# A change to a kernel

A Trainium2 kernel in Tile for eight cores. Each change is traced through the code before it is run; then its result is given, and at the end why.

## The inputs

From the reference program:

~~~python
kernel_name = 'mk_adj_resnorm_d1_adj_r2_4fe635'
_drawn_inputs = setup_float32
def setup_float32(seed: int=0):
    np.random.seed(seed)
    _w = jnp.asarray
    def _rec_inputs():
        import jax
        import jax.numpy as jnp
        _gk = jax.random.key(0)
        x = 7.22e-05 + 1 * jax.random.normal(jax.random.fold_in(_gk, 1), (32, 256, 256), jnp.float32)
        _a = jax.random.bernoulli(jax.random.fold_in(_gk, 2), 0.0625, (32, 256, 256))
        _a = jnp.logical_or(_a, jnp.swapaxes(_a, -1, -2))
        _a = jnp.logical_or(_a, jnp.eye(256, dtype=bool))
        _af = _a.astype(jnp.float32)
        _af = _af * jax.random.uniform(jax.random.fold_in(_gk, 3), (32, 256, 256), jnp.float32, 0.05, 1)
        adj = _af
        return (x, adj)
    x, adj = _rec_inputs()
    def _L0_gnn_setup():
        import jax, jax.numpy as jnp
        import numpy as np
        EMBED_DIM = 256
        NUM_HEADS = 8
        HEAD_DIM = EMBED_DIM // NUM_HEADS
        SCALE = HEAD_DIM ** (-0.5)
        B, S = (16, 512)
        key = jax.random.key(0)
        ks = jax.random.split(key, 12)
        init = lambda k, shape: jax.random.normal(k, shape, dtype=jnp.float32) * EMBED_DIM ** (-0.5)
        return {'x': jax.random.normal(ks[0], (B, S, EMBED_DIM), dtype=jnp.float32), 'adj_matrix': jax.random.uniform(ks[1], (B, S, S), dtype=jnp.float32), 'bond_matrix': jax.random.uniform(ks[2], (B, S, S), dtype=jnp.float32), 'Wq': init(ks[3], (EMBED_DIM, EMBED_DIM)), 'bq': jnp.zeros((EMBED_DIM,), jnp.float32), 'Wk': init(ks[4], (EMBED_DIM, EMBED_DIM)), 'bk': jnp.zeros((EMBED_DIM,), jnp.float32), 'Wv': init(ks[5], (EMBED_DIM, EMBED_DIM)), 'bv': jnp.zeros((EMBED_DIM,), jnp.float32), 'Wo': init(ks[6], (EMBED_DIM, EMBED_DIM)), 'bo': jnp.zeros((EMBED_DIM,), jnp.float32), 'seq_len': S}
    _L0_gnn_all = _L0_gnn_setup()
    _L0_gnn_in = {k: v for k, v in _L0_gnn_all.items() if k in ('Wq', 'bq', 'Wk', 'bk', 'Wv', 'bv', 'Wo', 'bo')}
    del _L0_gnn_all
    return {'x': x, 'adj': adj, 'L0_gnn_Wq': _L0_gnn_in['Wq'], 'L0_gnn_bq': _L0_gnn_in['bq'], 'L0_gnn_Wk': _L0_gnn_in['Wk'], 'L0_gnn_bk': _L0_gnn_in['bk'], 'L0_gnn_Wv': _L0_gnn_in['Wv'], 'L0_gnn_bv': _L0_gnn_in['bv'], 'L0_gnn_Wo': _L0_gnn_in['Wo'], 'L0_gnn_bo': _L0_gnn_in['bo']}
def setup_float32(seed=0):
    import zlib
    import numpy as np
    out = dict(_drawn_inputs(seed))
    spreads = {'L0_gnn_bq': (0.0, 0.457),
     'L0_gnn_bk': (0.0, 0.57),
     'L0_gnn_bv': (0.0, 0.1),
     'L0_gnn_bo': (0.0, 0.1)}
    factors = {}
    for name, (base, spread) in spreads.items():
        noise = np.random.default_rng([zlib.crc32(name.encode()), seed]).standard_normal(out[name].shape)
        drawn = base * np.exp(spread * noise) if base else spread * noise
        out[name] = jnp.asarray(drawn.astype(out[name].dtype))
    for name, factor in factors.items():
        out[name] = (out[name] * factor).astype(out[name].dtype)
    return out
def setup_inputs():
    return {k: jnp.asarray(v).astype(jnp.bfloat16) for k, v in setup_float32(0).items()}
~~~

## The kernel

This version passes the check below.

~~~python
from contextlib import ExitStack
from concourse import bass, mybir
from concourse.kernels.custom_comms.mesh import tile_mesh_allgather_device
from concourse.masks import make_identity
from concourse.replica_groups import (
    CoreAddress,
    get_dma_mask_from_physical,
    logical_to_physical_core_id,
)
BF16 = mybir.dt.bfloat16
F32 = mybir.dt.float32
AF = mybir.ActivationFunctionType
ALU = mybir.AluOpType
AX = mybir.AxisListType
POOL = mybir.EngineType.Pool
SP = mybir.EngineType.SP
B, S, E, H, D = 4, 256, 256, 8, 32
EPS = 1e-5
SCALE2 = 2.0 * D ** -0.5
CHIP = [list(range(8))]
SUM_FLOOR, SUM_CEIL = 1e-30, 1e30
CORES = ("core_a", "core_b", "hbm")
PLAN = """
Tw1 S01 cTw1:D S00 QK01 Q1 M01 eQK01:A S02 K1 M00 X01 S03 PBV eQ1:A V0 eK1:A M02 cBVP:A M03 S10 X02
QP1 X00 M10 cV0:A X03:m eQP1:A S13 QP0 S12 M13 M12 KP0 eKP0:D eQP0:A S11 X10 KP1 PV0 M11 eKP1:A V1
S20 X13:m N0 S22 WO cV1:A M20 T0 V2 cWO:A cT0:D PB X11:A cBO2:A cV2:A S21 M22 X12 X20 PV1 S23 V3 X22
R0 M21 C0 S31 X21:m st00:A N1 rs00:G M23 cV3:D T1 PV20 st01:A ev00:D ev01:A cT1:D X23:A R1 rs01:G C1
y00:A S30 N20 sh00 y01:A st10:A sh01 ev11:A T20 M31 cT20:A M30 ev10:A st11:A R20 PV21 C20 N21 st20:A
X31:m rs10:G S32 M32 S33 T21 R21 R31 X30 PV30 y10:G sh10 rs11:G ev20:A X32 y11:G M33a cT21:D sh11
C21 M33b R30 rc30 X33a cn30 rs20:G CA X33b st21:D rs21:A rca y20:G T30 CBa CB sh20 cT30:D ev21:D C30
cna ev30:D rcb cnb y21:A st30:A T31a rs30:A cT31a:D T31b cT31b:D C31a sh21 C31b y30:D st31:A sh30
rs31:A ev31:A y31:A sh31
"""
def input_shard_spec():
    return {"x": (CORES, None, None), "adj": (CORES, None, None)}
def route_to_rank0(arm):
    rank = arm.logical % 8
    me = logical_to_physical_core_id(arm.logical, 0)
    dst = logical_to_physical_core_id(arm.logical - rank, 0)
    to = CoreAddress.from_physical(dst)
    return rank, to.pnc, to.rid, get_dma_mask_from_physical(me, dst)
def arrivals_at_rank0(arm):
    dst = logical_to_physical_core_id(arm.logical, 0)
    return sum(
        get_dma_mask_from_physical(logical_to_physical_core_id(arm.logical + r, 0), dst).bit_count()
        for r in range(1, 8)
    )
def kernel(tc, ins, outs):
    nc = tc.nc
    x, adj, out = ins["x"], ins["adj"], outs[0]
    L = B - 1
    HALVED = (2, 3)
    with (
        tc.sbuf_pool(name="const", bufs=1) as const,
        tc.sbuf_pool(name="work", bufs=2) as work,
        tc.psum_pool(name="ps_s", bufs=2) as ps_s,
        tc.psum_pool(name="ps_m", bufs=3) as ps_m,
        tc.psum_pool(name="ps_c", bufs=1) as ps_c,
    ):
        wn = {k: const.tile([128, 2, E], BF16, name=f"wn_{k}") for k in "qko"}
        wTall = const.tile([128, 4, 2, E], BF16, name="wTall")
        wT = {k: wTall[:, i] for i, k in enumerate("qkvo")}
        bias = const.tile([128, 4, 2], BF16, name="bias")
        bvp = const.tile([128, 2], BF16, name="bvp")
        bo2 = const.tile([128, E], BF16, name="bo2")
        ones = const.tile([128, 128], BF16, name="ones")
        half = const.tile([128, 2], F32, name="half")
        eps = const.tile([128, 1], F32, name="eps")
        ident = const.tile([128, 128], BF16, name="ident")
        wop = const.tile([128, 2, E], BF16, name="wop")
        perm = const.tile([128, 2, 4, 2, D], BF16, name="perm")
        cent = const.tile([128, 2, E], BF16, name="cent")
        warm = const.tile([128, 256], BF16, name="warm")
        xT, aT = [
            [const.tile([128, 2, S], BF16, name=f"{n}T{b}")[:] for b in range(2)] for n in "xa"
        ]
        x23T, a23T = [const.tile([128, 2, 2 * S], BF16, name=f"{n}T23") for n in "xa"]
        for i in range(2):
            xT.append(x23T[:, :, i * S : (i + 1) * S])
            aT.append(a23T[:, :, i * S : (i + 1) * S])
        qk2 = [[const.tile([128, 2, S], BF16, name=f"qk23_{i}{g}") for g in range(2)] for i in range(2)]
        qk0 = [const.tile([128, S], BF16, name=f"qk0{i}") for i in range(2)]
        qk01 = const.tile([128, 2, S], BF16, name="qk01")
        qk1 = [const.tile([128, 2, S], BF16, name=f"qk1{i}") for i in range(2)]
        qT, kT = (
            [[qk0[i][:], qk01[:, i]], [qk1[i][:, g] for g in range(2)]]
            + [[qk2[i][g][:, n] for g in range(2)] for n in range(2)]
            for i in range(2)
        )
        va = [const.tile([128, 2, H, D + 1], BF16, name=f"va{b}") for b in range(B)]
        rall = const.tile([128, B, 2, H], F32, name="rall")
        yh = {(b, j): const.tile([128, E], BF16, name=f"yh{b}{j}") for b in range(B) for j in range(2)}
        landh = {(b, j): const.tile([128, 7, E], BF16, name=f"landh{b}{j}") for b in range(B) for j in range(2)}
        landings = [t[:] for t in landh.values()]
        safe = const.tile([128, 2], F32, name="safe")
        all_safe = const.tile([128, 8, 2], F32, name="all_safe")
        total = const.tile([128, 1], F32, name="total")
        verdict = const.tile([128, 1], mybir.dt.int32, name="verdict")
        ones32 = const.tile([128, 128], F32, name="ones32")
        ys = const.tile([128, B, 2, E], BF16, name="ys")
        every = const.tile([128, 8, B * 2 * E], BF16, name="every")
        def load_T(dst, src):
            nc.sync.dma_start_transpose(out=dst, in_=src)
        def load_w(k):
            nc.sync.dma_start(
                out=wn[k][:], in_=ins[f"L0_gnn_W{k}"][:, :].rearrange("(g p) e -> p g e", p=128)
            )
        def load_bias(i):
            src = ins[f"L0_gnn_b{'qkvo'[i]}"]
            nc.gpsimd.dma_start(out=bias[:, i], in_=src[:].rearrange("(g p) -> p g", p=128))
        nc.vector.memset(warm[:], 0.0)
        nc.scalar.preload_act_table_set("natural_log_exp_and_others")
        load_w("q")
        load_w("k")
        load_T(xT[0], x[0])
        load_T(aT[0], adj[0])
        load_T(xT[1], x[1])
        load_w("o")
        load_T(x23T[:], x[2:4].rearrange("b s e -> (b s) e"))
        load_T(wT["v"], ins["L0_gnn_Wv"][:, :])
        load_T(aT[1], adj[1])
        load_T(a23T[:], adj[2:4].rearrange("b s e -> (b s) e"))
        order = ExitStack()
        order.enter_context(tc.manual_schedule(engines={POOL}))
        make_identity(nc, ident[:])
        for i in range(4):
            load_bias(i)
        nc.vector.memset(ones[:], 1.0)
        nc.vector.memset(bo2[:], 0.0)
        nc.gpsimd.memset(half[:], -0.5)
        nc.gpsimd.memset(eps[:], EPS)
        for b in range(B):
            nc.gpsimd.memset(va[b][:, :, :, D : D + 1], 1.0)
        nc.gpsimd.memset(cent[:], -1.0 / E)
        for g in range(2):
            nc.gpsimd.tensor_scalar(
                cent[:, g, g * 128 : (g + 1) * 128], ident[:], -1.0 / E, None, op0=ALU.add
            )
        for g in range(2):
            nc.gpsimd.tensor_copy(
                wop[:, g].rearrange("p (r G d) -> p r G d", G=2, d=D),
                wn["o"][:, g].rearrange("p (G r d) -> p r G d", G=2, d=D),
            )
        nc.gpsimd.memset(ones32[:], 1.0)
        nc.gpsimd.memset(safe[:], 0.0)
        nc.gpsimd.memset(perm[:], 0.0)
        for g in range(2):
            nc.gpsimd.tensor_copy(perm[:, g, :, g], ident[:].rearrange("p (r d) -> p r d", d=D))
        def act_copy(o, i):
            nc.scalar.activation(o, i, AF.Copy)
        def dve_copy(o, i):
            nc.vector.tensor_copy(o, i)
        def transposes(p, src):
            for ec in range(2):
                for j in range(2):
                    nc.tensor.transpose(
                        p[:, ec, j * 128 : (j + 1) * 128], src[:, j, ec * 128 : (ec + 1) * 128], ident[:]
                    )
        def transpose_mm4(src):
            p = ps_m.tile([128, 2, 256], BF16, name="pt4", tag="m")
            transposes(p, src)
            return p
        def transpose4(dst, src, copy):
            copy(dst, transpose_mm4(src)[:])
        def transpose_w_mm(ks, g):
            p = ps_m.tile([128, len(ks), 2, 128], BF16, name="ptw", tag="m")
            for n, k in enumerate(ks):
                for ec in range(2):
                    nc.tensor.transpose(p[:, n, ec], wn[k][:, g, ec * 128 : (ec + 1) * 128], ident[:])
            return p
        def transpose_w_copy(ks, g, p, copy):
            i = "qkvo".index(ks[0])
            copy(wTall[:, i : i + len(ks), :, g * 128 : (g + 1) * 128], p[:])
        def transpose_w(ks, g, copy):
            transpose_w_copy(ks, g, transpose_w_mm(ks, g), copy)
        def proj_mm(which, b, g, p):
            for ec in range(2):
                nc.tensor.matmul(
                    p, wT[which][:, ec, g * 128 : (g + 1) * 128], xT[b][:, ec], start=ec == 0, stop=ec == 1
                )
        def biased_evac(dst, p, b, eng):
            if eng == "act":
                for n in range(2):
                    nc.scalar.activation(dst[:, n], p[:, n], AF.Identity, bias=b[:, n : n + 1])
            else:
                nc.vector.tensor_tensor(dst, p, b.unsqueeze(2).to_broadcast([128, 2, S]), op=ALU.add)
        def proj_qk_mm(which, b):
            p = ps_m.tile([128, 2, S], F32, name="pq", tag="m")
            for g in range(2):
                proj_mm(which, b, g, p[:, g])
            return p
        def proj_q0k0():
            pq = ps_m.tile([128, S], F32, name="pq0", tag="m")
            dummies(pq[:], 2)
            proj_mm("q", 0, 0, pq[:])
            pk = [
                ps_c.tile([128, 128], F32, name="pk0", tag="c"),
                ps_m.tile([128, 128], F32, name="pk1", tag="m"),
            ]
            cols = [slice(kc * 128, (kc + 1) * 128) for kc in range(2)]
            for p, c in zip(pk, cols):
                for ec in range(2):
                    nc.tensor.matmul(
                        p[:], wT["k"][:, ec, 0:128], xT[0][:, ec, c], start=ec == 0, stop=ec == 1
                    )
            nc.scalar.activation(qT[0][0], pq[:], AF.Identity, bias=bias[:, 0, 0:1])
            nc.vector.tensor_scalar(kT[0][0][:, cols[0]], pk[0][:], bias[:, 1, 0:1], None, op0=ALU.add)
            nc.scalar.activation(kT[0][0][:, cols[1]], pk[1][:], AF.Identity, bias=bias[:, 1, 0:1])
        def proj_qk_group_mm(b, g):
            p = ps_m.tile([128, 2, S], F32, name="pqk", tag="m")
            for i, k in enumerate("qk"):
                proj_mm(k, b, g, p[:, i])
            return p
        def proj_pair_mm(which, g):
            p = ps_m.tile([128, 2 * S], F32, name="pq2", tag="m")
            for ec in range(2):
                nc.tensor.matmul(
                    p[:], wT[which][:, ec, g * 128 : (g + 1) * 128], x23T[:, ec],
                    start=ec == 0, stop=ec == 1,
                )
            return p
        def proj_pair_evac(which, g, p, eng):
            i = "qk".index(which)
            dst, bp = qk2[i][g][:].rearrange("p b q -> p (b q)"), bias[:, i, g : g + 1]
            if eng == "act":
                nc.scalar.activation(dst, p[:], AF.Identity, bias=bp)
            else:
                nc.vector.tensor_scalar(dst, p[:], bp, None, op0=ALU.add)
        def proj_v_mm(b):
            p = ps_m.tile([128, 2, H, D], F32, name="pv", tag="m")
            for kc in range(2):
                for ec in range(2):
                    nc.tensor.matmul(
                        p[:, kc], xT[b][:, ec, kc * 128 : (kc + 1) * 128], wT["v"][:, ec],
                        start=ec == 0, stop=ec == 1,
                    )
            return p
        def prep_out_mm():
            p = ps_m.tile([128, 2, E], F32, name="pw", tag="m")
            for a in range(2):
                for g in range(2):
                    nc.tensor.matmul(
                        p[:, a], wop[:, g, a * 128 : (a + 1) * 128], cent[:, g], start=g == 0, stop=g == 1
                    )
            return p
        def prep_bias_rows_mm():
            p = ps_m.tile([128, 2], F32, name="pbv", tag="m")
            for a in range(2):
                for g in range(2):
                    nc.tensor.matmul(
                        p[:, a : a + 1], perm[:, g, 2 * a : 2 * a + 2].rearrange("p r G d -> p (r G d)"),
                        bias[:, 2, g : g + 1], start=g == 0, stop=g == 1,
                    )
            return p
        def prep_bias_mm():
            p = ps_m.tile([1, E], F32, name="pb", tag="m")
            for a in range(2):
                nc.tensor.matmul(p[:], bvp[:, a : a + 1], wT["o"][:, a], start=a == 0, stop=False)
            for g in range(2):
                nc.tensor.matmul(p[:], bias[:, 3, g : g + 1], cent[:, g], start=False, stop=g == 1)
            return p
        def unit_mm(b, u):
            if b not in HALVED:
                s = ps_s.tile([128, 2, 2, S], F32, name="s", tag="s")
                for kc in range(2):
                    for hh in range(2):
                        g, r = divmod(2 * u + hh, 4)
                        rw = slice(32 * r, 32 * r + 32)
                        nc.tensor.matmul(
                            s[:, hh, kc], kT[b][g][rw, kc * 128 : (kc + 1) * 128], qT[b][g][rw, :],
                            start=True, stop=True,
                        )
                return s
            j, a = divmod(u, 2)
            s = ps_s.tile([128, 2, 2, 2, 128], F32, name="s2", tag="s")
            for g in range(2):
                for kc in range(2):
                    for rr in range(2):
                        r = 2 * a + rr
                        rw = slice(32 * r, 32 * r + 32)
                        nc.tensor.matmul(
                            s[:, rr, g, kc], kT[b][g][rw, kc * 128 : (kc + 1) * 128],
                            qT[b][g][rw, j * 128 : (j + 1) * 128], start=True, stop=True,
                        )
            return s
        def parts(b, u):
            n = 2 if (b, u) == (L, 3) else 4
            return [slice(i, i + n) for i in range(0, 4, n)]
        def unit_mult(b, u, s, m, pieces):
            if b not in HALVED:
                nc.vector.tensor_tensor(
                    m, s[:], aT[b].unsqueeze(1).to_broadcast([128, 2, 2, S]), op=ALU.mult
                )
                return
            j, a = divmod(u, 2)
            for i in (parts(b, u)[k] for k in pieces):
                n = i.stop - i.start
                nc.vector.tensor_tensor(
                    m[:, i], s[:].rearrange("p r g k q -> p (r g) k q")[:, i],
                    aT[b][:, :, j * 128 : (j + 1) * 128].unsqueeze(1).to_broadcast([128, n, 2, 128]),
                    op=ALU.mult,
                )
        def unit_exp(b, u, m, pT, pieces):
            if b not in HALVED:
                nc.scalar.activation(pT[:, 2 * u : 2 * u + 2], m, AF.Exp, scale=SCALE2)
                return
            j, a = divmod(u, 2)
            for i in (parts(b, u)[k] for k in pieces):
                nc.scalar.activation(
                    pT[:, j, 4 * a + i.start : 4 * a + i.stop], m[:, i], AF.Exp, scale=SCALE2
                )
        def pv_tile(alt=False, n=H):
            if alt:
                return ps_m.tile([128, n, D + 1], F32, name="cm", tag="m")
            return ps_c.tile([128, n, D + 1], F32, name="c", tag="c")
        def flat(c):
            return c[:].rearrange("p h d -> p (h d)")[:, 0 : 32 * c.shape[1]]
        def pv_mm(b, j, pT, c, rows, base=0):
            for r in rows:
                for g in range(2):
                    h = 4 * g + r
                    for kc in range(2):
                        if b in HALVED:
                            lhs = pT[:, j, 2 * r + g, kc]
                        else:
                            lhs = pT[:, h, kc, j * 128 : (j + 1) * 128]
                        nc.tensor.matmul(
                            c[:, 2 * r + g - base], lhs, va[b][:, kc, h], start=kc == 0, stop=kc == 1
                        )
        def sums(bj, c, base):
            return rall[:, bj[0], bj[1], base : base + c.shape[1]].unsqueeze(2)
        def recip(bj, c, base=0):
            nc.vector.reciprocal(sums(bj, c, base), c[:, :, D : D + 1])
        def scale_heads(bj, c, o, base=0):
            nc.vector.tensor_tensor(
                o.rearrange("p (h d) -> p h d", d=D), c[:, :, 0:D],
                sums(bj, c, base).to_broadcast([128, c.shape[1], D]), op=ALU.mult,
            )
        def pv_norm(b, js, cs, outs, base=0):
            for j, c in zip(js, cs):
                recip((b, j), c, base)
            for j, c, o in zip(js, cs, outs):
                scale_heads((b, j), c, o, base)
        def ctx_T_mm(cns, blocks):
            pt = ps_m.tile([128, len(blocks), 128 * len(cns)], BF16, name="pt", tag="m")
            for i, cn in enumerate(cns):
                for k, a in enumerate(blocks):
                    nc.tensor.transpose(
                        pt[:, k, i * 128 : (i + 1) * 128], cn[:, a * 128 : (a + 1) * 128], ident[:]
                    )
            return pt
        def ctx_T_copy(pt, copy):
            cT = work.tile(list(pt.shape), BF16, name="cT", tag="cT", bufs=4)
            copy(cT[:], pt[:])
            return cT
        def ctx_T(cns, blocks, copy):
            return ctx_T_copy(ctx_T_mm(cns, blocks), copy)
        def dummies(dst, n):
            for _ in range(n):
                nc.tensor.matmul(dst, warm[:, 0:128], warm[:, 0 : dst.shape[1]], start=True, stop=True)
        def out_res(b, js, pool="m", dummy=0):
            if pool == "s":
                o = ps_s.tile([128, 4, E], F32, name="ol", tag="s")[:, 0 : len(js)]
            elif pool == "c":
                o = ps_c.tile([128, len(js), E], F32, name="oc", tag="c")
            else:
                o = ps_m.tile([128, len(js), E], F32, name="o", tag="m")
            dummies(o[:, 0], dummy)
            for i, j in enumerate(js):
                for ec in range(2):
                    nc.tensor.matmul(
                        o[:, i], xT[b][:, ec, j * 128 : (j + 1) * 128], cent[:, ec],
                        start=i + ec == 0, stop=False,
                    )
                nc.tensor.matmul(o[:, i], ones[:], bo2[:], start=False, stop=False)
            return o
        def out_ctx(o, cT, blocks=(0, 1), last=True):
            n = o.shape[1]
            for i in range(n):
                for k, a in enumerate(blocks):
                    nc.tensor.matmul(
                        o[:, i], cT[:, k, i * 128 : (i + 1) * 128], wT["o"][:, a],
                        start=False, stop=last and k == len(blocks) - 1 and i == n - 1,
                    )
        def stats_act(o):
            n = o.shape[1]
            sq = work.tile([128, E], F32, name="sqa", tag="sqa")
            ss = work.tile([128, n], F32, name="ssa", tag="ssa", bufs=4)
            for j in range(n):
                nc.scalar.activation(sq[:], o[:, j], AF.Square, accum_out=ss[:, j : j + 1])
            return ss
        def rstd_act(ss, scale):
            nc.scalar.activation(ss, ss, AF.Ln, scale=scale, bias=eps[:])
            nc.scalar.activation(ss, ss, AF.Exp, scale=-0.5)
        def count_safe():
            r = rall[:].rearrange("p b j h -> p (b j h)")
            lim = work.tile([128, B * 2 * H], F32, name="lim")
            ok = work.tile([128, B * 2 * H], F32, name="ok")
            nc.vector.tensor_scalar(lim[:], r, 1.0 / SUM_CEIL, 1.0 / SUM_FLOOR, op0=ALU.max, op1=ALU.min)
            nc.vector.tensor_tensor(ok[:], lim[:], r, op=ALU.is_equal)
            nc.vector.reduce_sum(safe[:, 0:1], ok[:], axis=AX.X)
        def load_verdict():
            p = ps_c.tile([128, 16], F32, name="pf", tag="c")
            nc.tensor.matmul(p[:], ones32[:], all_safe[:].rearrange("p r f -> p (r f)"), start=True, stop=True)
            nc.vector.reduce_sum(total[:], p[:], axis=AX.X)
            nc.vector.tensor_copy(verdict[:], total[:])
            return nc.values_load(verdict[0:1, 0:1])
        def attend_with_max(b):
            xs = work.tile([128, 2, E], BF16, name="xs", bufs=1)
            adjs = work.tile([128, 2, S], BF16, name="adjs", bufs=1)
            for t, src in ((xs, x), (adjs, adj)):
                nc.gpsimd.dma_start(out=t[:], in_=src[bass.ds(b, 1)].rearrange("b (j p) e -> p (b j) e", p=128))
            xT = work.tile([128, 2, S], BF16, name="xTx", bufs=1)
            transpose4(xT[:], xs, dve_copy)
            qk = [work.tile([128, 2, S], BF16, name=f"qkx{i}", bufs=1) for i in range(2)]
            vx = work.tile([128, 2, H, D + 1], BF16, name="vx", bufs=1)
            for i in range(2):
                for g in range(2):
                    p = ps_m.tile([128, S], F32, name="px", tag="m")
                    for ec in range(2):
                        nc.tensor.matmul(
                            p[:], wTall[:, i, ec, g * 128 : (g + 1) * 128], xT[:, ec], start=ec == 0, stop=ec == 1
                        )
                    nc.vector.tensor_scalar(qk[i][:, g], p[:], bias[:, i, g : g + 1], None, op0=ALU.add)
            p = ps_m.tile([128, 2, H, D], F32, name="pvx", tag="m")
            for kc in range(2):
                for ec in range(2):
                    nc.tensor.matmul(
                        p[:, kc], xT[:, ec, kc * 128 : (kc + 1) * 128], wT["v"][:, ec], start=ec == 0, stop=ec == 1
                    )
            dve_copy(vx[:, :, :, 0:D], p[:])
            nc.gpsimd.memset(vx[:, :, :, D : D + 1], 1.0)
            for j in range(2):
                c = ps_c.tile([128, H, D + 1], F32, name="cx", tag="c")
                for a in range(2):
                    s = ps_s.tile([128, 4, S], F32, name="sx", tag="s")
                    for n in range(4):
                        r, g = 2 * a + n // 2, n % 2
                        rw = slice(32 * r, 32 * r + 32)
                        nc.tensor.matmul(
                            s[:, n], qk[0][rw, g, j * 128 : (j + 1) * 128], qk[1][rw, g], start=True, stop=True
                        )
                    z = work.tile([128, 4, S], F32, name="zx", bufs=1)
                    top = work.tile([128, 4], F32, name="top", bufs=1)
                    e = work.tile([128, 4, S], BF16, name="ex", bufs=1)
                    nc.vector.tensor_tensor(
                        z[:], s[:], adjs[:, j].unsqueeze(1).to_broadcast([128, 4, S]), op=ALU.mult
                    )
                    nc.vector.reduce_max(top[:], z[:], axis=AX.X)
                    nc.vector.tensor_tensor(
                        z[:], z[:], top[:].unsqueeze(2).to_broadcast([128, 4, S]), op=ALU.subtract
                    )
                    nc.scalar.activation(e[:], z[:], AF.Exp, scale=SCALE2)
                    pt = ps_m.tile([128, 4, 2, 128], BF16, name="ptx", tag="m")
                    for n in range(4):
                        for kc in range(2):
                            nc.tensor.transpose(pt[:, n, kc], e[:, n, kc * 128 : (kc + 1) * 128], ident[:])
                    et = work.tile([128, 4, 2, 128], BF16, name="etx", bufs=1)
                    dve_copy(et[:], pt[:])
                    for n in range(4):
                        r, g = 2 * a + n // 2, n % 2
                        for kc in range(2):
                            nc.tensor.matmul(
                                c[:, 4 * a + n], et[:, n, kc], vx[:, kc, 4 * g + r], start=kc == 0, stop=kc == 1
                            )
                rs = work.tile([128, H, 1], F32, name="rsx", bufs=1)
                cn = work.tile([128, E], BF16, name="cnx", bufs=1)
                nc.vector.reciprocal(rs[:], c[:, :, D : D + 1])
                nc.vector.tensor_tensor(
                    cn[:].rearrange("p (h d) -> p h d", d=D), c[:, :, 0:D], rs[:].to_broadcast([128, H, D]),
                    op=ALU.mult,
                )
                cT = ctx_T([cn[:]], (0, 1), dve_copy)
                o = ps_m.tile([128, 1, E], F32, name="ox", tag="m")
                for ec in range(2):
                    nc.tensor.matmul(
                        o[:, 0], xT[:, ec, j * 128 : (j + 1) * 128], cent[:, ec], start=ec == 0, stop=False
                    )
                nc.tensor.matmul(o[:, 0], ones[:], bo2[:], start=False, stop=False)
                out_ctx(o, cT)
                ss = stats_act(o)
                rstd_act(ss[:], 1.0 / E)
                nc.scalar.activation(
                    ys[:, bass.ds(b, 1), j].rearrange("p b e -> p (b e)"), o[:, 0], AF.Copy, scale=ss[:]
                )
        def redo_with_max():
            with tc.For_i(0, B, 1) as b:
                attend_with_max(b)
            tile_mesh_allgather_device(
                tc, every[:], ys[:].rearrange("p b j e -> p (b j e)"),
                "R p f -> S p R f", replica_groups=CHIP,
            )
            nc.gpsimd.dma_start(
                out=out.rearrange("(r b) (j p) e -> p r (b j) e", b=B, p=128),
                in_=every[:].rearrange("p r (n e) -> p r n e", e=E),
            )
        with tc.collective(replica_groups=CHIP, shared_outs=[*landings, all_safe[:]], sems=17) as cc:
            ships, sent = [], []
            out_bj = out.rearrange("(r b) (j p) e -> b j p r e", b=B, p=128)
            def ship(src, mine, landing, theirs):
                sem = len(ships)
                sent.append((cc.sems[8 + sem], src))
                for arm in tc.SwitchCoreId([POOL, SP], n=128):
                    rank, pnc, rid, mask = route_to_rank0(arm)
                    if rank:
                        cc.remote_dma(
                            landing[:, rank - 1], src, remote_sem=cc.sems[sem],
                            pid=pnc, routing_id=rid, dma_engine_mask=mask,
                            local_sem=cc.sems[8 + sem],
                        )
                        if sem == 7:
                            for done, buf in sent:
                                cc.wait_inc(
                                    done, mask.bit_count(), acquire_for_writing=[buf], block_collective=True
                                )
                    else:
                        if not ships:
                            cc.wait_entry_barrier(synchronizes=landings)
                        nc.sync.dma_start(out=mine, in_=src)
                        cc.wait_inc(cc.sems[sem], arrivals_at_rank0(arm), acquire=[landing[:]])
                        for dst, part in theirs:
                            nc.sync.dma_start(out=dst, in_=part)
                ships.append(1)
            def ship_half(b, j):
                ship(
                    yh[b, j][:], out[b, j * 128 : (j + 1) * 128], landh[b, j],
                    [(out_bj[b, j][:, 1:8], landh[b, j][:])],
                )
            pTs = {}
            s_t, m_t = {}, {}
            t = {}
            cn = {
                (b, j): const.tile([128, E], BF16, name=f"cn{b}{j}") for b in range(B) for j in range(2)
            }
            def scores(b, u):
                s_t[b, u] = unit_mm(b, u)
            def masked(b, u, pieces=(0,)):
                if b not in pTs:
                    shape = [128, 2, H, 2, 128] if b in HALVED else [128, H, 2, S]
                    pTs[b] = work.tile(shape, BF16, name="pT", tag="pT")
                if (b, u) not in m_t:
                    pair = (b, u & ~1) in PAIRS
                    n, k = (8, 4) if pair else (4, 2)
                    shape = [128, n, 2, 128] if b in HALVED else [128, k, 2, S]
                    m = work.tile(shape, BF16, name="m", tag=f"m{n}", bufs=6 if pair else 2)
                    if pair:
                        m_t[b, u & ~1, "pair"] = m[:]
                        for i in range(2):
                            m_t[b, (u & ~1) + i] = m[:, i * n // 2 if b in HALVED else i * k // 2 :][
                                :, 0 : n // 2 if b in HALVED else k // 2
                            ]
                    else:
                        m_t[b, u] = m[:]
                unit_mult(b, u, s_t[b, u], m_t[b, u], pieces)
            def weights(b, u, pieces=(0,)):
                unit_exp(b, u, m_t[b, u], pTs[b], pieces)
            def weigh(b, u):
                if (b, u & ~1) not in PAIRS:
                    weights(b, u)
                elif u % 2:
                    dst = pTs[b][:, u // 2] if b in HALVED else pTs[b][:, 2 * u - 2 : 2 * u + 2]
                    nc.scalar.activation(dst, m_t[b, u & ~1, "pair"], AF.Exp, scale=SCALE2)
            def full_pv(b):
                t["PV", b] = [pv_tile(), pv_tile(alt=True)]
                for rows in ((0, 1), (2, 3)):
                    for j in range(2):
                        pv_mm(b, j, pTs[b], t["PV", b][j], rows)
            def full_norm(b):
                pv_norm(b, range(2), t["PV", b], [cn[b, j][:] for j in range(2)])
            def half_pv(b, j, alt=False, dummy=0):
                c = t["PV", b, j] = pv_tile(alt)
                dummies(flat(c), dummy)
                pv_mm(b, j, pTs[b], c, range(4))
            def quarter_pv(rows, base, dummy):
                c = t["PV", base] = pv_tile(alt=True, n=4)
                dummies(flat(c), dummy)
                pv_mm(L, 1, pTs[L], c, rows, base=base)
            def out_tile(b, j):
                return t["R", b][:, j] if b not in HALVED else t["R", b, j][:, 0]
            def stats(b, j, eng):
                o = out_tile(b, j)
                if eng == "act":
                    ss = work.tile([128, 1], F32, name="ss", tag="ss", bufs=8)
                    sq = work.tile([128, E], F32, name="sq", tag="sq")
                    nc.scalar.activation(sq[:], o, AF.Square, accum_out=ss[:])
                    t["ss", b, j] = (ss[:], 1.0 / E)
                else:
                    st = work.tile([128, 6], F32, name="st", tag="st")
                    mv = work.tile([128, 2], F32, name="mv", tag="ss", bufs=8)
                    nc.vector.bn_stats(st[:], o)
                    nc.vector.bn_aggr(mv[:], st[:])
                    t["ss", b, j] = (mv[:, 1:2], 1.0)
            def rstd(b, j, eng):
                ss, scale = t["ss", b, j]
                if eng == "act":
                    rstd_act(ss, scale)
                else:
                    nc.gpsimd.tensor_scalar(ss, ss, scale, EPS, op0=ALU.mult, op1=ALU.add)
                    nc.gpsimd.tensor_tensor(ss, ss, half[:, 0:1], op=ALU.pow)
            def evac(b, j, eng):
                if SCALED_BY[b, j] == "pool":
                    oc = t["ev", b, j] = work.tile([128, E], F32, name="oc", tag="oc", bufs=3)
                    copier(eng)(oc[:], out_tile(b, j))
            def scale(b, j, eng):
                ss = t["ss", b, j][0]
                if eng == "act":
                    nc.scalar.activation(yh[b, j][:], out_tile(b, j), AF.Copy, scale=ss)
                elif eng == "dve":
                    nc.vector.tensor_scalar(yh[b, j][:], out_tile(b, j), ss, None, op0=ALU.mult)
                else:
                    nc.gpsimd.tensor_tensor(
                        yh[b, j][:], t["ev", b, j][:], ss.to_broadcast([128, E]), op=ALU.mult
                    )
            def gather_batch(b, eng):
                oc = t["ev", b] = work.tile([128, 2, E], F32, name="ocb", bufs=1)
                copier(eng)(oc[:], t["R", b][:])
            def finish_batch(b):
                oc = t["ev", b]
                sq = work.tile([128, 2, E], F32, name="sqb", bufs=1)
                nc.gpsimd.tensor_tensor(sq[:], oc[:], oc[:], op=ALU.mult)
                n = E // 2
                while n:
                    nc.gpsimd.tensor_tensor(sq[:, :, 0:n], sq[:, :, 0:n], sq[:, :, n : 2 * n], op=ALU.add)
                    n //= 2
                ss = sq[:, :, 0]
                nc.gpsimd.tensor_scalar(ss, ss, 1.0 / E, EPS, op0=ALU.mult, op1=ALU.add)
                nc.gpsimd.tensor_tensor(ss, ss, half[:], op=ALU.pow)
                for j in range(2):
                    nc.gpsimd.tensor_tensor(
                        yh[b, j][:], oc[:, j], sq[:, j, 0:1].to_broadcast([128, E]), op=ALU.mult
                    )
            def put(key, value):
                t[key] = value
            def warmup(n):
                wp = ps_m.tile([128, 256], F32, name="wp", tag="m")
                dummies(wp[:], n)
            def copier(e):
                return act_copy if e == "act" else dve_copy
            do = {
                "Tw1": lambda e: put("Tw1", transpose_w_mm("qk", 1)),
                "cTw1": lambda e: transpose_w_copy("qk", 1, t["Tw1"], copier(e)),
                "QK01": lambda e: put("QK01", proj_qk_group_mm(0, 1)),
                "eQK01": lambda e: biased_evac(qk01[:], t["QK01"][:], bias[:, 0:2, 1], e),
                "PBV": lambda e: put("PBV", prep_bias_rows_mm()),
                "cBVP": lambda e: copier(e)(bvp[:], t["PBV"][:]),
                "WO": lambda e: put("WO", prep_out_mm()),
                "cWO": lambda e: copier(e)(wT["o"], t["WO"][:]),
                "PB": lambda e: put("PB", prep_bias_mm()),
                "cBO2": lambda e: copier(e)(bo2[0:1, :], t["PB"][:]),
                "M33a": lambda e: masked(L, 3, (0,)),
                "M33b": lambda e: masked(L, 3, (1,)),
                "X33a": lambda e: weights(L, 3, (0,)),
                "X33b": lambda e: weights(L, 3, (1,)),
                "PV30": lambda e: half_pv(L, 0, alt=True, dummy=3),
                "R30": lambda e: put(("R", L, 0), out_res(L, (0,), "s", dummy=2)),
                "R31": lambda e: put(("R", L, 1), out_res(L, (1,), "s", dummy=2)),
                "CA": lambda e: quarter_pv((0, 1), 0, 2),
                "CBa": lambda e: quarter_pv((2,), 4, 0),
                "CB": lambda e: pv_mm(L, 1, pTs[L], t["PV", 4], (3,), base=4),
                "rc30": lambda e: recip((L, 0), t["PV", L, 0]),
                "cn30": lambda e: scale_heads((L, 0), t["PV", L, 0], cn[L, 0][:]),
                "rca": lambda e: recip((L, 1), t["PV", 0]),
                "cna": lambda e: scale_heads((L, 1), t["PV", 0], cn[L, 1][:, 0:128]),
                "rcb": lambda e: recip((L, 1), t["PV", 4], 4),
                "cnb": lambda e: scale_heads((L, 1), t["PV", 4], cn[L, 1][:, 128:256], 4),
                "T31a": lambda e: put("T31a", ctx_T_mm([cn[L, 1][:]], (0,))),
                "T31b": lambda e: put("T31b", ctx_T_mm([cn[L, 1][:]], (1,))),
                "cT31a": lambda e: put("cT31a", ctx_T_copy(t["T31a"], copier(e))),
                "cT31b": lambda e: put("cT31b", ctx_T_copy(t["T31b"], copier(e))),
                "C31a": lambda e: out_ctx(t["R", L, 1], t["cT31a"], (0,), last=False),
                "C31b": lambda e: out_ctx(t["R", L, 1], t["cT31b"], (1,)),
            }
            for b in range(B):
                do[f"V{b}"] = lambda e, b=b: put(("V", b), proj_v_mm(b))
                do[f"cV{b}"] = lambda e, b=b: copier(e)(va[b][:, :, :, 0:D], t["V", b][:])
                for u in range(4):
                    do[f"S{b}{u}"] = lambda e, b=b, u=u: scores(b, u)
                    if (b, u) != (L, 3):
                        do[f"M{b}{u}"] = lambda e, b=b, u=u: masked(b, u)
                        do[f"X{b}{u}"] = lambda e, b=b, u=u: weigh(b, u)
            for k in "qk":
                w = k.upper()
                i = "qk".index(k)
                do[f"{w}1"] = lambda e, k=k: put((k, 1), proj_qk_mm(k, 1))
                do[f"e{w}1"] = lambda e, k=k, i=i: biased_evac(qk1[i][:], t[k, 1][:], bias[:, i], e)
                for g in range(2):
                    do[f"{w}P{g}"] = lambda e, k=k, g=g: put((k, "P", g), proj_pair_mm(k, g))
                    do[f"e{w}P{g}"] = lambda e, k=k, g=g: proj_pair_evac(k, g, t[k, "P", g], e)
            for b in range(2):
                do[f"PV{b}"] = lambda e, b=b: full_pv(b)
                do[f"N{b}"] = lambda e, b=b: full_norm(b)
                do[f"T{b}"] = lambda e, b=b: put(("T", b), ctx_T_mm([cn[b, j][:] for j in range(2)], (0, 1)))
                do[f"cT{b}"] = lambda e, b=b: put(("cT", b), ctx_T_copy(t["T", b], copier(e)))
                do[f"R{b}"] = lambda e, b=b: put(("R", b), out_res(b, (0, 1)))
                do[f"C{b}"] = lambda e, b=b: out_ctx(t["R", b], t["cT", b])
            for b in HALVED:
                for j in range(2):
                    i = (b, j)
                    if b != L:
                        do[f"PV{b}{j}"] = lambda e, i=i: half_pv(*i)
                        do[f"N{b}{j}"] = lambda e, i=i: pv_norm(i[0], (i[1],), (t[("PV", *i)],), (cn[i][:],))
                        do[f"R{b}{j}"] = lambda e, i=i: put(
                            ("R", *i), out_res(i[0], (i[1],), "mc"[i[1]], dummy=3 * i[1])
                        )
                    if i != (L, 1):
                        do[f"T{b}{j}"] = lambda e, i=i: put(("T", *i), ctx_T_mm([cn[i][:]], (0, 1)))
                        do[f"cT{b}{j}"] = lambda e, i=i: put(("cT", *i), ctx_T_copy(t[("T", *i)], copier(e)))
                        do[f"C{b}{j}"] = lambda e, i=i: out_ctx(t[("R", *i)], t[("cT", *i)])
            for b in range(2):
                do[f"evb{b}"] = lambda e, b=b: gather_batch(b, e)
                do[f"yb{b}"] = lambda e, b=b: finish_batch(b)
            for b in range(B):
                for j in range(2):
                    i = (b, j)
                    do[f"st{b}{j}"] = lambda e, i=i: stats(*i, e)
                    do[f"rs{b}{j}"] = lambda e, i=i: rstd(*i, e)
                    do[f"ev{b}{j}"] = lambda e, i=i: evac(*i, e)
                    do[f"y{b}{j}"] = lambda e, i=i: scale(*i, e)
                    do[f"sh{b}{j}"] = lambda e, i=i: ship_half(*i)
            with tc.manual_schedule(
                engines={mybir.EngineType.PE, mybir.EngineType.DVE, mybir.EngineType.Activation}
            ):
                warmup(10)
                transpose_w("q", 0, act_copy)
                transpose_w("k", 0, dve_copy)
                proj_q0k0()
                engines = {"A": "act", "D": "dve", "G": "pool", "m": "pair", "": None}
                steps = [(name, engines[e]) for name, _, e in (step.partition(":") for step in PLAN.split())]
                PAIRS = {(int(n[1]), int(n[2]) - 1) for n, e in steps if e == "pair"}
                SCALED_BY = {(b, j): dict(steps).get(f"y{b}{j}") for b in range(B) for j in range(2)}
                for name, eng in steps:
                    do[name](eng)
                count_safe()
            flag_sem = cc.sems[-1]
            inc = cc.remote_dma_broadcast_einops(
                all_safe[:], safe[:], remote_sem=flag_sem, repeat="R p f -> S p R f"
            )
            cc.wait_inc(flag_sem, inc, acquire=[all_safe[:]])
        order.close()
        verdict_value = load_verdict()
        with tc.If(verdict_value != 8 * 128 * B * 2 * H):
            redo_with_max()
~~~

## The check

Each version is built for the chip and then run in the instruction-level simulator with its race detector on. The run must end, and the outputs must be finite and agree with the reference within bounds. A version can fail by a data race, a semaphore race, a deadlock, NaN or inf, wrong values, a read of memory that it has not written, or a refusal by the build. The simulator fills memory that was never written with NaN and refuses most reads of bytes that still belong to an earlier tile. Tile gives a tile its slot at its first write; tiles of one tag take their slots in the order in which the code first writes them, while other ready work may be reordered; a deadlock over slots is found when the kernel is built.

## Change 1, to the kernel above

~~~diff
--- before.py
+++ after.py
@@ -21,15 +21,15 @@
 SUM_FLOOR, SUM_CEIL = 1e-30, 1e30
 CORES = ("core_a", "core_b", "hbm")
 PLAN = """
-Tw1 S01 cTw1:D S00 QK01 Q1 M01 eQK01:A S02 K1 M00 X01 S03 PBV eQ1:A V0 eK1:A M02 cBVP:A M03 S10 X02
-QP1 X00 M10 cV0:A X03:m eQP1:A S13 QP0 S12 M13 M12 KP0 eKP0:D eQP0:A S11 X10 KP1 PV0 M11 eKP1:A V1
-S20 X13:m N0 S22 WO cV1:A M20 T0 V2 cWO:A cT0:D PB X11:A cBO2:A cV2:A S21 M22 X12 X20 PV1 S23 V3 X22
-R0 M21 C0 S31 X21:m st00:A N1 rs00:G M23 cV3:D T1 PV20 st01:A ev00:D ev01:A cT1:D X23:A R1 rs01:G C1
-y00:A S30 N20 sh00 y01:A st10:A sh01 ev11:A T20 M31 cT20:A M30 ev10:A st11:A R20 PV21 C20 N21 st20:A
-X31:m rs10:G S32 M32 S33 T21 R21 R31 X30 PV30 y10:G sh10 rs11:G ev20:A X32 y11:G M33a cT21:D sh11
-C21 M33b R30 rc30 X33a cn30 rs20:G CA X33b st21:D rs21:A rca y20:G T30 CBa CB sh20 cT30:D ev21:D C30
-cna ev30:D rcb cnb y21:A st30:A T31a rs30:A cT31a:D T31b cT31b:D C31a sh21 C31b y30:D st31:A sh30
-rs31:A ev31:A y31:A sh31
+Tw1 S01 cTw1:D QK01 eQK01:A K1 Q1 M01 S02 X01 eQ1:A WO eK1:D S03 KP0 M02 M03 S00 V0 M00 cWO:A X02
+eKP0:A cV0:A PBV cBVP:A S13 QP0 S10 M13 KP1 M10 X03:A eQP0:A eKP1:A X00 S12 QP1 S11 PB M12 PV0
+eQP1:A S23 V1 cBO2:A M11 S22 X13:m N0 cV1:A T0 M23 R0 cT0:D X10 S21 C0 X11:m X12 M22 st00:A st01:A
+V2 S20 PV1 X22 rs00:G rs01:G ev01:A M21 S30 M20 ev00:A y00:A sh00 X20 y01:A R1 cV2:A N1 S31 M30
+X23:A X21:m T1 cT1:D PV21 C1 N21 S32 sh01 st11:A M31 st10:A PV20 N20 ev11:A ev10:A V3 X30 T20 cV3:D
+cT20:D T21 S33 M32 M33a X31:m cT21:A R20 C20 rs11:G PV30 y11:G R21 sh11 C21 rc30 st20:A rs10:G y10:G
+R30 X32 M33b st21:A X33a ev20:A X33b sh10 rs20:G y20:D sh20 CA ev21:D R31 cn30 rs21:G T30 CBa rca
+cna cT30:D T31a CB C30 y21:A st30:A cT31a:D rs30:A ev30:A rcb y30:A cnb T31b cT31b:D sh21 C31a C31b
+st31:A ev31:A sh30 rs31:A y31:A sh31
 """
 def input_shard_spec():
     return {"x": (CORES, None, None), "adj": (CORES, None, None)}
~~~

### Trace

1. The diff has one hunk, the string `PLAN`. It reorders the steps on PE, DVE and ACT and moves some engines: `eK1:D`, `eKP0:A`, `y20:D`, `y21:A`, `st21:A`, `rs30:A`, `y30:A`. Pair marks go from X03, X13, X21, X31 to X13, X11, X21, X31. Ships now run 00, 01, 11, 10, 20, 21, 30, 31. Touched: tag `m` (3 PSUM slots), `s` (2), `c` (1), SBUF tags `pT`, `m4`, `m8`, `cT`, `ss`, `oc`, and the `cc.sems` numbering.

2. Is any step missing or unknown? S00–S33, M00–M32 with M33a/b, every V, cV, PV, N, R, T, cT, C, st, rs, y and the eight sh occur once, with the split batch-3 names (CA, CBa, CB, rca, rcb, T31a/b, C31a/b) present. Each name is a key of `do`, and each `t[...]` is put before it is read, for example `Tw1` before `cTw1`, and `CBa` before `CB`, which reads `t["PV", 4]`.

3. Tag `m`: does a slot need a reader that comes later? Before the plan: wp=1, ptw=2 and 3, pq0=4, pk1=5, all evacuated inline except wp, which has no reader.
Tw1=6; QK01=7 needs 4; K1=8 needs 5; Q1=9 needs 6 (`cTw1` done). WO=10 needs 7 (`eQK01`). KP0=11 needs 8 (`eK1`). V0=12 needs 9 (`eQ1`). PBV=13 needs 10 (`cWO`). QP0=14 needs 11 (`eKP0`). KP1=15 needs 12 (`cV0`). QP1=16 needs 13 (`cBVP`). PB=17 needs 14 (`eQP0`). PV0's alt=18 needs 15 (`eKP1`). Every one of these precedes.

4. Middle of tag `m`: V1=19 needs 16 (`eQP1`). T0=20 needs 17 (`cBO2`). R0=21 needs 18 (`N0`). V2=22 needs 19 (`cV1`). PV1's alt=23 needs 20 (`cT0`). R1=24 needs 21, whose last readers are `y00` and `y01`, both just before R1. T1=25 needs 22 (`cV2`). V3=26 needs 23 (`N1`). T20=27 can take the slot of 25 (`cT1`) or of 24; st11, st10, ev11 and ev10 are all ahead, and y11 and y10 read the SBUF copy because they are `:G`.

5. End of tag `m`: T21=28 can take the other of 24 and 25 (`cT1`). R20=29 needs 26 (`cV3`). PV30=30 needs 27 (`cT20`). CA=31 needs 28 (`cT21`). T30=32 needs 29; `y20:D` is earlier. CBa=33 needs 30 (`cn30`). T31a=34 needs 31 (`cna`). T31b=35 needs 32 (`cT30`). No PSUM wait points forward here.

6. Tag `s`: order S01, S02, S03, S00, S13, S10, S12, S11, S23, S22, S21, S20, S30, S31, S32, S33, R30, R31. Each needs the mask two back. S03 has M01, S00 has M02, S13 has M03, S10 has M00, S12 has M13, S11 has M10, S23 has M12, S22 has M11, S21 has M23, S20 has M22, S30 has M21, S31 has M20, S32 has M30, S33 has M31, R30 has M32, R31 has M33b. All precede.
Tag `c`: pk0, PV0, PV1, PV21, PV20, R21, with N0, N1, N21 and N20 each before its successor.

7. Non-pair masks, tag `m4`, two slots: M01, M02, M03, M00, M23, M22, M32, M33a. X03 is now `:A`, so (0,2) is no longer in `PAIRS` and M03 uses this tag. M03 needs X01, which is earlier. M00 needs M02's slot, freed by X02, but the text reads `M02 M03 S00 V0 M00 cWO:A X02`: X02 is written after M00. Is that a cycle?
On ACT, X02 follows eQ1 and cWO. cWO needs WO, which PE runs before S03 and which waits for `wop` and `cent` from Pool and for eQK01's slot. X02 itself needs M02, ahead of M00 on DVE. Nothing on ACT up to X02, and nothing on PE up to WO, needs M00. DVE merely stalls until X02 ends. The manual schedule names engines, and on its face orders each queue; its body is not printed.

8. The rest of `m4`: M23 needs X03, M22 needs X00, M32 needs X22, M33a needs X23; all earlier. Pairs are (1,2), (1,0), (2,0), (3,0): four tiles against `bufs=6`, so no reuse. For batch 1 with u=1, `pTs[b][:, 2 * u - 2 : 2 * u + 2]` is 0:4 and the tile is `[128, 4, 2, S]`; the shapes agree. Each pair needs both masks first: M12 and M13 before X13, M10 and M11 before X11, M20 and M21 before X21, M30 and M31 before X31. They are.

9. `pT` has two slots. pTs[2] is first written by X22, after PV0; pTs[3] by X31, after PV1. PV0 follows X00 to X03 and cV0. PV1 follows X13, X11 and cV1. PV21 follows X22 and X23; PV20 follows X21. PV30 follows X31 and cV3. CA follows X32, CBa follows X33a, CB follows X33b. No unwritten weights are read.

10. Constants: S02 and S03 use head group 1, written by `eQK01:A` earlier. S23 follows all four pair evacuations, `eQP1` being immediately before it. PB uses `bvp` after cBVP and `wT["o"]` after cWO. R0 adds `bo2`, and `cBO2:A` stands ahead of it, so the residual does not see the memset zero. C0 follows cWO.

11. New engine choices: `eK1:D` adds a PSUM tile and a broadcast SBUF bias into bf16 SBUF. That is one PSUM tensor input, within the VectorE limit the Trainium skill gives on its PSUM page. `y20:D` is a `tensor_scalar` with a pointer scalar on PSUM. `rs30:A` uses Ln and Exp from the loaded set. All eight `st` are `:A`, so each `ss` is a sum of squares scaled by 1/E, and eight tiles fit `bufs=8`. `oc` is used twice of three.

12. Tag `cT`, four slots: the fifth, cT30, needs C0; cT31a needs C1; cT31b needs C20. All are earlier.

13. Accumulation bits: the Trainium skill's PSUM page says a `first_mm` clears the whole bank's bits on the quadrants written. R31's open group lives alone in its `s` slot. Between CBa and CB only completed column groups share slot 33. R21 and C21 own the `c` bank with no other tile there.

14. Ships: `sem = len(ships)` numbers by call order, the same on every core, and landing and destination follow (b, j), so swapping 11 with 10 keeps them matched. Every y precedes its sh. On Pool, rs11 and y11 come before sh11, and rs10 and y10 before sh10. Rank 0's Pool or SP may wait on the other cores' arrivals, but the other cores do not wait on those later steps. The eighth ship, sh31, still has sem 7 and drains `sent`.

15. No fault follows from the printed lines. The riskiest new access is M00 taking M02's slot before X02 in text. It closes because X02's ACT and PE predecessors never need M00, leaving a stall instead of a loop. The remaining doubt is how the builder treats a slot freed by a later-written step. The forecast is a pass.

Verdict before the run: it passes the check (chance of passing: 80 in 100).

### Result

The version deadlocked.

~~~text
concourse.bass_interp.DeadlockException: Deadlock detected!
Tile qk01_136 (needed by I-269, InstActivation from kernel.py::184) is waiting for a slot of tag 'qk01' (without tag= or offset=, a tile's tag is its name) of pool 'const' (bufs=1); all of that tag's slots are held by qk01_135.
If the tiles on a line above must be live at the same time, raise bufs= for their tag or give some of them another tag.
Core 0, ins I-270, InstActivation from kernel.py::184 deadlocked waiting for instruction I-269, InstActivation from kernel.py::184 to start in instruction I-270
Core 0, ins I-285, InstMatmult from kernel.py::269 deadlocked waiting for instruction I-269, InstActivation from kernel.py::184 to complete in instruction I-285
Core 0, ins I-285, InstMatmult from kernel.py::269 deadlocked waiting for instruction I-270, InstActivation from kernel.py::184 to complete in instruction I-285
Core 0, ins I-286, InstMatmult from kernel.py::269 deadlocked waiting for instruction I-285, InstMatmult from kernel.py::269 to start in instruction I-286
Core 0, ins I-287, InstMatmult from kernel.py::269 deadlocked waiting for instruction I-286, InstMatmult from kernel.py::269 to start in instruction I-287
Core 0, ins I-287, InstMatmult from kernel.py::269 deadlocked waiting for instruction I-285, InstMatmult from /op
~~~

## Trying a fix

The message says qk01_136 wants the one slot of tag `qk01`, held by qk01_135. Two printed tiles bear that name: `qk0 = [... name=f"qk0{i}" ...]` makes qk0[1], which is kT[0][0], and the next line makes `qk01`. The activations I-269 and I-270 are the two of `eQK01:A`. They need qk0[1] released, so both its readers, S01 and S00, must end. The earlier plan had both before eQK01. Change 1 puts S00 after S02 and S03 on PE, and S02 (likely the matmuls I-285 to I-287; the message is cut after them) reads `qk01`. So eQK01 waits for S00, S00 for S02, S02 for eQK01. A repair can give the tiles separate slots. Moving S00 forward would undo the new order; a distinct name keeps it. No other const names coincide.

~~~diff
--- before.py
+++ after.py
@@ -81,5 +81,5 @@
         qk2 = [[const.tile([128, 2, S], BF16, name=f"qk23_{i}{g}") for g in range(2)] for i in range(2)]
         qk0 = [const.tile([128, S], BF16, name=f"qk0{i}") for i in range(2)]
-        qk01 = const.tile([128, 2, S], BF16, name="qk01")
+        qk01 = const.tile([128, 2, S], BF16, name="qkg1")
         qk1 = [const.tile([128, 2, S], BF16, name=f"qk1{i}") for i in range(2)]
         qT, kT = (
~~~

With its own tag, the group-1 tile no longer waits for S00, so eQK01 and then S02, S03 and S00 can go on. The price is at most 1 KiB per partition; the printed tiles come to roughly 180 KB of about 208 KiB, so it fits. The order of PSUM tags `m`, `s` and `c` recounts without a forward wait. M00 still waits for X02, written later, but nothing ahead of X02 needs M00. A hidden second fault is the main doubt. Chance of passing: 88 in 100.

The patched version passed the check.

The patched version passed, so separate tags for the two tiles close the cycle, and no second fault showed in the check. The patch cures the fault: it adds no order, keeps every step of change 1 and gives up only 512 bytes per partition. Renaming the `qk0` tiles instead would serve as well. The patched version was not run on a chip.

## Why change 1 failed

The rule stands in the message: without `tag=` or `offset=` a tile's tag is its name. With `bufs=1` the second tile of a name can be written only after every access to the first has ended. The kernel before change 1 was protected by `S01 cTw1:D S00 QK01`, which put both readers of `kT[0][0]` ahead of `eQK01`; the duplicate name did no harm there.

On a chip. The build stops while the instructions are being ordered, so no program exists and nothing reaches a chip.

On a chip. The build stops while the instructions are being ordered, so no program exists and nothing reaches a chip.

The trace in hindsight. Step 10 went wrong: "S02 and S03 use head group 1, written by `eQK01:A` earlier." It checked that the write is listed before the read, but not whether the write can start. Its target was assumed to be memory of its own.

Step 1 listed the SBUF tags `pT`, `m4`, `m8`, `cT`, `ss` and `oc`, and no step expanded the names of the `const` tiles. Setting `name=f"qk0{i}"` for i=1 beside `name="qk01"`, and then following the readers of `kT[0][0]` through the new PE order, would have shown the fault. Step 1's list of moved engines is also false in part, though without bearing on the deadlock: `y21:A` and `rs30:A` stood in the old plan already, so `rs30:A` is no new choice in step 11 either, while the moves to `ev00:A`, `cT21:A`, `rs21:G` and `ev30:A` are left out.

Step 6 was content that `M02` precedes `S00`. `M02` needs `S02`, so in the failing version the `s` order held but was never worked through. Step 7 asked only what needs `M00`; that wait is indeed no cycle, and the patched version passed with it in place, but the step missed that `eQK01`, on ACT ahead of `X02`, needs `S00`. Step 15's "No fault follows from the printed lines" is false: the equal names and the changed PE order are both printed, and `M00`, which it called riskiest, is not in the loop. The slot recounts in steps 3 to 5, 8 and 12 stand.

To carry over. When a reordering moves a last reader past another tile's first write, expand every formatted tile name: tiles of one pool with equal names and without `tag=` or `offset=` share that tag's `bufs` slots, and with `bufs=1` the second tile's first write waits for all accesses of the first. That is a deadlock when one of those accesses itself waits for the write, directly or through its engine's order.
